# A change to a kernel

A Trainium2 kernel in raw Bass. Each change is traced through the code before it is run; then its result is given, and at the end why.

## The inputs

From the reference program:

~~~python
kernel_name = 'mk_prb_d1_jaxref_r4_970e04'
~~~

The reference program's inputs, by name, type and shape:

~~~text
L0_attn_x: float32 [8, 1024, 256]
L0_attn_q: float32 [256]
L0_attn_k: float32 [256]
L0_attn_log_decay: float32 [16]
L0_attn_norm_weight: float32 [256]
L0_attn_o_w: float32 [256, 256]
L0_ffn_w_gate: float32 [8, 256]
L0_ffn_w1: float32 [8, 256, 128]
L0_ffn_w2: float32 [8, 128, 256]
L0_ffn_w3: float32 [8, 256, 128]
L0_ffn_sw1: float32 [256, 256]
L0_ffn_sw2: float32 [256, 256]
L0_ffn_sw3: float32 [256, 256]
L0_ffn_expert_bias: float32 [8]
~~~

## The kernel

This version passes the check below. Parts that the changes do not touch are left out, as marked.

~~~python
import concourse.bass as bass
from concourse import mybir
from contextlib import ExitStack
P = 128
TOKENS, DIM = 8192, 256
KC = DIM // P
TILE = 512
HALF = TILE // 2
TT = TILE // P
NT = TOKENS // TILE
NB = NT // 2
NTT = TOKENS // P
E = 8
GRP = 4
HID = 128
TOPK = 2
ROWT = TOPK * NTT
FIRST_ROW_TILE = NT // 2
RPT = ROWT // (NT - FIRST_ROW_TILE)
ROW_TILES = NT - FIRST_ROW_TILE
RG = 4
PAIRS = E * E
LN_EPS, RMS_EPS = 1e-5, 1e-6
CLOCK_PRODUCTS = 16
FAR = 1e38
LEAST = 1.1754944e-38
C_IDENT, C_HEADS, C_THR8, C_THR4, C_POS, C_IOTA, C_PAIR = 0, 128, 256, 320, 336, 464, 472
C_END = 473
S_Q, S_K, S_NW, S_LD, S_EB, S_END = 0, 2, 4, 6, 8, 16
def build(nc, x, small, w_gate, w_up, w_down, w_o, w1, w2, w3, consts, out):
    f32, f32r, bf16 = mybir.dt.float32, mybir.dt.float32r, mybir.dt.bfloat16
    ALU = mybir.AluOpType
    ACT = mybir.ActivationFunctionType
    AX = mybir.AxisListType
    V, G, A, T = nc.vector, nc.gpsimd, nc.scalar, nc.tensor
    x_v = x.rearrange("(n p) d -> p n d", p=P)
    out_v = out.rearrange("(n p) d -> p n d", p=P)
    codes_dram = nc.dram_tensor("row_codes", (ROWT, P), bf16, kind="Internal").ap()
    ctx = ExitStack()
    with ctx:
        def sb(name, shape, dt=f32):
            return ctx.enter_context(nc.sbuf_tensor(name, shape, dt))
        def bank(name):
            return ctx.enter_context(nc.psum_tensor(name, [P, 512], f32))
        def sem(name):
            return ctx.enter_context(nc.semaphore(name))
        x_sb = sb("x_sb", [P, NTT, DIM])
        e_sb = sb("e_sb", [P, KC, TOKENS])
        raw_up = e_sb[:, 0, 1024:2048].rearrange("p (k n) -> p k n", k=KC)
        raw_down = e_sb[:, 0, 2048:2560].rearrange("p (k n) -> p k n", k=KC)
        raw_o = e_sb[:, 0, 2560:3072].rearrange("p (k n) -> p k n", k=KC)
        raw_gate = e_sb[:, 0, 3072:3072 + KC * E].rearrange("p (k n) -> p k n", k=KC)
        w1_sb = e_sb[:, 0, 4096:6144].rearrange("p (k g h) -> p k g h", k=KC, g=E)
        w3_sb = e_sb[:, 1, 4096:6144].rearrange("p (k g h) -> p k g h", k=KC, g=E)
        w2_sb = e_sb[:, 0, 0:E * DIM].rearrange("p (g d) -> p g d", g=E)
        codes_bc = e_sb[:, 1, 0:RPT * P].bitcast(bf16).rearrange("p (u n) -> p u n", u=2)
        xn = sb("xn", [P, 2, TT, DIM])
        xh = sb("xh", [P, 2, KC, TILE], f32r)
        xl = sb("xl", [P, 2, KC, TILE], f32r)
        act_out = sb("act_out", [P, 2, TILE])
        hh = sb("hh", [P, 2, 2, TILE], f32r)
        hl = sb("hl", [P, 2, 2, TILE], f32r)
        sq = sb("sq", [P, KC, TILE])
        gate_rows = sq[0:2 * E, 1, :]
        ssq_rows = sq[:, 0, 0:P]
        pair_hot_t = [t[:, :, :, :].rearrange("p a b n -> p (a b n)") for t in (hh, hl)]
        pair_w = [xn[:, u, :, :].rearrange("p a (b g e) -> p (a b) g e", g=E, e=E) for u in (0, 1)]
        wup_h = sb("wup_h", [P, KC, 512], f32r)
        wup_l = sb("wup_l", [P, KC, 512], f32r)
        wdn_h = sb("wdn_h", [P, KC, DIM], f32r)
        wdn_l = sb("wdn_l", [P, KC, DIM], f32r)
        wo_h = sb("wo_h", [P, KC, DIM], f32r)
        wo_l = sb("wo_l", [P, KC, DIM], f32r)
        wg_hl = sb("wg_hl", [P, KC, 2, E], f32r)
        cst = sb("cst", [P, C_END])
        ident = cst[:, C_IDENT:C_IDENT + P]
        heads = cst[:, C_HEADS:C_HEADS + P]
        thr8 = cst[:, C_THR8:C_THR8 + 64].rearrange("p (j i) -> p j i", j=E)
        thr4 = cst[:, C_THR4:C_THR4 + 16].rearrange("p (j i) -> p j i", j=GRP)
        pos = cst[:, C_POS:C_POS + ROWT]
        iota = cst[:, C_IOTA:C_IOTA + E]
        pair_no = cst[:, C_PAIR:C_PAIR + 1]
        par = sb("par", [P, S_END])
        ones = sb("ones", [P, P])
        lam = sb("lam", [P, KC])
        qk = sb("qk", [P, KC])
        c_col = sb("c_col", [P, KC])
        o_scale = sb("o_scale", [P, KC])
        stats = sb("stats", [P, TT, 6])
        mean_var = sb("mean_var", [P, TT, 2])
        var_eps = sb("var_eps", [P, 2, TT])
        neg_mean = sb("neg_mean", [P, 2, TT])
        rstd = sb("rstd", [P, 2, TT])
        shift = sb("shift", [P, 2, TT])
        power = sb("power", [P, E])
        ms = sb("ms", [P, NTT])
        rms = sb("rms", [P, NTT])
        logit = sb("logit", [P, E, E])
        top = sb("top", [P, E])
        prob = sb("prob", [P, E, E])
        total = sb("total", [P, E])
        score = sb("score", [P, E, E])
        gscore = sb("gscore", [P, E, GRP])
        grank = sb("grank", [P, E, GRP])
        diff = sb("diff", [P, E, E, E])
        flat_diff = diff[:, :, :, :].rearrange("p t j i -> p (t j i)")
        gdiff = flat_diff[:, 0:E * GRP * GRP].rearrange("p (t j i) -> p t j i", t=E, j=GRP)
        scaled_pick = flat_diff[:, 0:2 * E * E].rearrange("p (r e) -> p r e", e=E)
        rank = sb("rank", [P, E, E])
        pick = sb("pick", [P, ROWT, E], bf16)
        pick_w = sb("pick_w", [P, ROWT, E])
        row_w = sb("row_w", [P, ROWT])
        row_e = sb("row_e", [P, ROWT])
        x8 = sb("x8", [P, KC, E])
        ab = sb("ab", [P, 3, PAIRS])
        a_hl = sb("a_hl", [P, HID], f32r)
        group_hot = sq[:, 0, :].bitcast(bf16).rearrange("p (j g) -> p j g", g=E)
        row_g = sq[:, 1, 0:ROWT]
        code = sq[:, 1, 128:128 + ROWT]
        a_t = sq[:, 1, 256:256 + HID]
        count = sb("count", [P, E])
        ends = sb("ends", [P, E])
        past = flat_diff.bitcast(bf16).rearrange("p (j g) -> p j g", g=E)
        code_t = sb("code_t", [P, P], bf16)
        row_w_now = sb("row_w_now", [P, 2, RPT])
        warm = sb("warm", [P, 1])
        h_sum = sb("h_sum", [P, PAIRS])
        tp = [bank("tp0"), bank("tp1")]
        up = [bank("up0"), bank("up1"), bank("up2")]
        dn = [bank("dn0"), bank("dn1")]
        misc = bank("misc")
        m_gate = misc[:, 0:2 * E * TT]
        m_ssq = misc[:, P:2 * P]
        m_ssq_rows = misc[:, 2 * P:3 * P]
        m_ab = misc[:, 256:256 + 2 * PAIRS + 7 * E]
        m_wide = misc[:, 384:512]
        att = [tp, dn]
        x_in = [sem("x_in0"), sem("x_in1")]
        small_in, bias_in, cst_in = sem("small_in"), sem("bias_in"), sem("cst_in")
        x_first = sem("x_first")
        up_in, gate_in, w13_in = sem("up_in"), sem("gate_in"), sem("w13_in")
        down_in, o_in = sem("down_in"), sem("o_in")
        w2_in = sem("w2_in")
        codes_out = sem("codes_out")
        codes_in = [sem("codes_in0"), sem("codes_in1")]
        stored = sem("stored")
        ones_set = sem("ones_set")
        setup = sem("setup")
        decay_exp, power_set, qk_sum = sem("decay_exp"), sem("power_set"), sem("qk_sum")
        params = sem("params")
        o_scaled = sem("o_scaled")
        w_hi, w_lo = sem("w_hi"), sem("w_lo")
        stat_step = sem("stat_step")
        ln_stats = sem("ln_stats")
        rstd_step, rstd_ready = sem("rstd_step"), sem("rstd_ready")
        xn_ready = sem("xn_ready")
        tp_ready = sem("tp_ready")
        xh_ready, xl_ready = sem("xh_ready"), sem("xl_ready")
        e_ready = sem("e_ready")
        up_ready = sem("up_ready")
        silu_ready, h_ready = sem("silu_ready"), sem("h_ready")
        hh_ready, hl_ready = sem("hh_ready"), sem("hl_ready")
        sq_ready, sq_added = sem("sq_ready"), sem("sq_added")
        gate_ready, gate_sb = sem("gate_ready"), sem("gate_sb")
        ssq_ready, ssq_sb = sem("ssq_ready"), sem("ssq_sb")
        misc_ready = sem("misc_ready")
        ms_read, logit_read = sem("ms_read"), sem("logit_read")
        dn_ready, y_ready = sem("dn_ready"), sem("y_ready")
        route = sem("route")
        exp_ready = sem("exp_ready")
        rms_ready = sem("rms_ready")
        x8_ready, ab_read = sem("x8_ready"), sem("ab_read")
        eh_ready, el_ready = sem("eh_ready"), sem("el_ready")
        att_ready = sem("att_ready")
        o_ready = sem("o_ready")
        place = sem("place")
        count_ready, code_ready, code_tr = sem("count_ready"), sem("code_ready"), sem("code_tr")
        a_tr, a_ready = sem("a_tr"), sem("a_ready")
        code_sb = sem("code_sb")
        hot_ready, pair_w_ready = sem("hot_ready"), sem("pair_w_ready")
        roww_ready = sem("roww_ready")
        gathered = sem("gathered")
        row_silu = sem("row_silu")
        reduced = sem("reduced")
        zeros_set = sem("zeros_set")
        h_pairs, routed, first8_ready = sem("h_pairs"), sem("routed"), sem("first8_ready")
        ROUTE_STEPS = 21
        def token_tile(i, t):
            return x_sb[:, bass.ds(TT * i + t, 1), :].rearrange("p a d -> p (a d)")
        block = ctx.enter_context(nc.Block())
        @block.sync
        def _(sp):
            sp.dma_start(x_sb[:, 0:2, :], x_v[:, 0:2, :]).then_inc(x_first, 16)
            sp.dma_start(x_sb[:, 2:TT, :], x_v[:, 2:TT, :]).then_inc(x_in[0], 16)
            sp.dma_start(par[:, 0:S_EB], small[:, 0:S_EB]).then_inc(small_in, 16)
            sp.dma_start(x_sb[:, TT:2 * TT, :], x_v[:, TT:2 * TT, :]).then_inc(x_in[1], 16)
            for k in range(KC):
                sp.dma_start(w1_sb[:, k, :, :], w1[:, k * P:(k + 1) * P, :].rearrange("g p h -> p g h"))\
                    .then_inc(w13_in, 16)
                sp.dma_start(w3_sb[:, k, :, :], w3[:, k * P:(k + 1) * P, :].rearrange("g p h -> p g h"))\
                    .then_inc(w13_in, 16)
            sp.dma_start(raw_down, w_down.rearrange("(k p) n -> p k n", p=P)).then_inc(down_in, 16)
            sp.dma_start(raw_o, w_o.rearrange("(k p) n -> p k n", p=P)).then_inc(o_in, 16)
            sp.dma_start(par[:, S_EB:S_END], small[0:1, S_EB:S_END].to_broadcast([P, E])).then_inc(bias_in, 16)
            with sp.Fori(1, NB) as b:
                for u in range(2):
# ... lines 207 to 213 left out
            def store(i):
                sp.wait_ge(o_ready, TT * i + TT)
                sp.dma_start(out_v[:, bass.ds(TT * i, TT), :],
                             x_sb[:, bass.ds(TT * i, TT), :]).then_inc(stored, 16)
# ... lines 218 to 224 left out
            for u in range(2):
                sp.dma_start(codes_bc[:, u, :], codes_dram[RPT * u:RPT * (u + 1), :]
                             .rearrange("(o j) n -> o (j n)", o=1).to_broadcast([P, RPT * P]))\
                    .then_inc(codes_in[u], 16)
            with sp.Fori(3, FIRST_ROW_TILE) as i:
                store(i)
            sp.dma_start(w2_sb, w2.rearrange("g h d -> h g d")).then_inc(w2_in, 16)
            with sp.Fori(0, (NT - FIRST_ROW_TILE) // 2 - 1) as b:
                for u in range(2):
                    i = FIRST_ROW_TILE + 2 * b + u
                    sp.wait_ge(hot_ready, 2 * b + u + 1)
                    sp.dma_start(codes_bc[:, u, :],
                                 codes_dram[bass.ds(RPT * (2 * b + u + 2), RPT), :]
                                 .rearrange("(o j) n -> o (j n)", o=1).to_broadcast([P, RPT * P]))\
                        .then_inc(codes_in[u], 16)
                    store(i)
# ... lines 241 to 246 left out
        def _(pool):
            G.memset(power[:, :], -0.5).then_inc(power_set, 1)
            pool.wait_ge(power_set, 1)
            def token_scale(i, u):
                pool.wait_ge(ln_stats, 2 * i + 2)
                if not (isinstance(i, int) and i < 2):
                    pool.wait_ge(xn_ready, TT * (i - 1))
                G.tensor_tensor(rstd[:, u, :], var_eps[:, u, :], power[:, 0:TT], ALU.pow).then_inc(rstd_step, 1)
                pool.wait_ge(rstd_step, i + 1)
                G.tensor_tensor(shift[:, u, :], neg_mean[:, u, :], rstd[:, u, :], ALU.mult).then_inc(rstd_ready, 1)
            def sum_squares(i):
                pool.wait_ge(sq_ready, 2 * i + 2)
                G.tensor_tensor(sq[:, 0, :], sq[:, 0, :], sq[:, 1, :], ALU.add).then_inc(sq_added, 1)
            def h_lo(i, u, m):
                pool.wait_ge(hh_ready, 2 * i + m + 1)
                G.tensor_tensor(hl[:, u, m, :], act_out[:, m, :], hh[:, u, m, :].bitcast(f32),
                                ALU.subtract).then_inc(hl_ready, 1)
            def rms_factors(b):
                pool.wait_ge(ms_read, 2 * b + 2)
                at = bass.ds(E * b, E)
                G.tensor_tensor(rms[:, at], ms[:, at], power[:, :], ALU.pow).then_inc(rms_ready, 1)
            def weight_lo(lo, hi, raw, n):
                pool.wait_ge(w_hi, n)
                G.tensor_tensor(lo, raw, hi.bitcast(f32), ALU.subtract).then_inc(w_lo, 1)
            def batch(b, first=False, last=False):
                for u in range(2):
                    i = 2 * b + u
                    if not (first and u == 0):
                        sum_squares(i - 1)
                    if not last:
                        token_scale(i + 2, u)
                    h_lo(i, u, 0)
                    if u == 1 and not first:
                        rms_factors(b - 1)
                    if last and u == 1:
                        e_lo(0, 0)
                    if first and u == 0:
                        weight_lo(wdn_l[:, :, :], wdn_h[:, :, :], raw_down, 3)
                    elif first:
                        weight_lo(wo_l[:, :, :], wo_h[:, :, :], raw_o, 4)
                    h_lo(i, u, 1)
            def e_lo(i, u):
                for h in range(2):
                    half = slice(h * HALF, (h + 1) * HALF)
                    pool.wait_ge(eh_ready, 2 * i + h + 1)
                    G.tensor_tensor(xl[:, u, :, half], e_sb[:, :, bass.ds(TILE * i + h * HALF, HALF)],
                                    xh[:, u, :, half].bitcast(f32), ALU.subtract).then_inc(el_ready, 1)
# ... lines 294 to 313 left out
        def _(act):
# ... lines 315 to 319 left out
            def normalize(i, u):
                act.wait_ge(rstd_ready, i + 1)
                if not (isinstance(i, int) and i < 2):
                    act.wait_ge(tp_ready, 2 * i - 2)
                for t in range(TT):
                    A.activation(xn[:, u, t, :], token_tile(i, t), ACT.Identity, bias=shift[:, u, t:t + 1],
                                 scale=rstd[:, u, t:t + 1]).then_inc(xn_ready, 1)
            def x_hi(i, u):
                for k in range(KC):
                    act.wait_ge(tp_ready, 2 * i + k + 1)
                    A.activation(xh[:, u, k, :], tp[k][:, :], ACT.Copy).then_inc(xh_ready, 1)
            def silu(i, m, first=False):
                act.wait_ge(up_ready, 4 * i + 2 * m + 1)
                if not first:
                    act.wait_ge(hl_ready, 2 * i + m - 1)
                A.activation(act_out[:, m, :], up[2 * m][:, :], ACT.Silu).then_inc(silu_ready, 1)
            def h_hi(i, u, m, first=False):
                act.wait_ge(h_ready, 2 * i + m + 1)
                if not first:
                    act.wait_ge(dn_ready, 2 * i - 2)
                A.activation(hh[:, u, m, :], act_out[:, m, :], ACT.Copy).then_inc(hh_ready, 1)
            def gate_copy(i):
                act.wait_ge(gate_ready, i + 1)
                if not (isinstance(i, int) and i == 0):
                    act.wait_ge(sq_added, i)
                A.activation(gate_rows, up[1][0:2 * E, :], ACT.Copy).then_inc(gate_sb, 1)
            def ssq_copy(i):
                act.wait_ge(ssq_ready, i + 1)
                A.activation(ssq_rows, m_ssq_rows, ACT.Copy).then_inc(ssq_sb, 1)
            def squares(i):
                act.wait_ge(e_ready, 2 * i + 2)
                act.wait_ge(misc_ready, i + 1)
                for k in range(KC):
                    A.activation(sq[:, k, :], e_sb[:, k, bass.ds(TILE * i, TILE)], ACT.Square,
                                 scale=c_col[:, k:k + 1]).then_inc(sq_ready, 1)
            def router_exp(b):
                act.wait_ge(route, ROUTE_STEPS * b + 2)
                A.activation(prob[:, :, :], prob[:, :, :], ACT.Exp).then_inc(exp_ready, 1)
            def weight_hi(hi, raw):
                A.activation(hi, raw, ACT.Copy).then_inc(w_hi, 1)
            def down_weights():
                act.wait_ge(down_in, 16)
                weight_hi(wdn_h[:, :, :], raw_down)
            def output_weights():
                act.wait_ge(o_in, 16)
                act.wait_ge(params, 1)
                for k in range(KC):
                    A.activation(raw_o[:, k, :], raw_o[:, k, :], ACT.Copy, scale=o_scale[:, k:k + 1])\
                        .then_inc(o_scaled, 1)
                act.wait_ge(o_scaled, KC)
                weight_hi(wo_h[:, :, :], raw_o)
            def batch(b, first=False, last=False):
                for u in range(2):
                    i = 2 * b + u
                    silu(i, 0, first and u == 0)
                    if not (first and u == 0):
                        squares(i - 1)
                    if last and u == 1:
                        act.wait_ge(misc_ready, NT - 1)
                        e_hi_half(0, 0, 0)
                        e_hi_half(0, 0, 1)
                    else:
                        x_hi(i + 1, 1 - u)
                    if u == 0 and not first:
                        router_exp(b - 1)
                    else:
                        h_hi(i, u, 0, first)
                    silu(i, 1, first and u == 0)
                    if u == 0 and not first:
                        h_hi(i, u, 0)
                    if first:
                        (down_weights, output_weights)[u]()
                    gate_copy(i)
                    if not (first and u == 0):
                        ssq_copy(i - 1)
                    h_hi(i, u, 1, first)
                    if not last:
                        normalize(i + 2, u)
                    elif u == 1:
                        router_exp(b)
            def e_hi_half(i, u, h):
                A.activation(xh[:, u, :, h * HALF:(h + 1) * HALF], e_sb[:, :, bass.ds(TILE * i + h * HALF, HALF)],
                             ACT.Copy).then_inc(eh_ready, 1)
            def e_hi(i, u, h):
                act.wait_ge(att_ready, 2 * i + h - 3)
                e_hi_half(i, u, h)
            act.wait_ge(up_in, 16)
            weight_hi(wup_h[:, :, :], raw_up)
            normalize(0, 0)
            x_hi(0, 0)
            act.wait_ge(gate_in, 16)
            weight_hi(wg_hl[:, :, 0, :], raw_gate)
            normalize(1, 1)
            batch(0, first=True)
            with act.Fori(1, NB - 1) as b:
                batch(b)
            batch(NB - 1, last=True)
            act.wait_ge(misc_ready, NT)
            e_hi_half(1, 1, 0)
            e_hi_half(1, 1, 1)
            squares(NT - 1)
# ... lines 421 to 432 left out
            def rows(n, u, last=False):
                act.wait_ge(roww_ready, n + 1)
                for q in range(RPT // RG):
# ... lines 436 to 438 left out
                    for r in range(RG):
                        j = RG * q + r
                        A.activation(act_out[:, q % 2, r * HID:(r + 1) * HID],
                                     up[q % 2][:, r * HID:(r + 1) * HID], ACT.Silu,
                                     scale=row_w_now[:, u, j:j + 1]).then_inc(row_silu, 1)
                    if q < 2 and not last:
                        e_hi(FIRST_ROW_TILE + n + 1, 1 - u, q)
            with act.Fori(0, ROW_TILES // 2 - 1) as b:
# ... lines 447 to 451 left out
        def _(dve):
            at_setup = 0
            def done(ins):
                nonlocal at_setup
                at_setup += 1
                ins.then_inc(setup, 1)
                dve.wait_ge(setup, at_setup)
            def bn(i, tiles=range(TT)):
                for t in tiles:
                    V.bn_stats(stats[:, t, :], token_tile(i, t)).then_inc(stat_step, 1)
            def wait_bn(i):
                dve.wait_ge(stat_step, 2 * TT * i + TT)
            def aggregate(i):
                for t in range(TT):
                    V.bn_aggr(mean_var[:, t, :], stats[:, t, :]).then_inc(stat_step, 1)
            def finish_stats(i, u):
                dve.wait_ge(stat_step, 2 * TT * i + 2 * TT)
                if not (isinstance(i, int) and i < 2):
                    dve.wait_ge(rstd_ready, i - 1)
                V.tensor_scalar(var_eps[:, u, :], mean_var[:, :, 1], LN_EPS, None, ALU.add).then_inc(ln_stats, 1)
                V.tensor_scalar(neg_mean[:, u, :], mean_var[:, :, 0], -1.0, None, ALU.mult).then_inc(ln_stats, 1)
            def x_lo(i, u, k):
                dve.wait_ge(xh_ready, 2 * i + k + 1)
                V.tensor_tensor(xl[:, u, k, :], tp[k][:, :], xh[:, u, k, :].bitcast(f32),
                                ALU.subtract).then_inc(xl_ready, 1)
            def scan(i, u, k):
                if u:
                    dve.wait_ge(e_ready, 2 * i + k - 1)
                start = e_sb[:, k, bass.ds(TILE * i - 1, 1)] if u else 0.0
                V.tensor_tensor_scan(e_sb[:, k, bass.ds(TILE * i, TILE)], lam[:, k:k + 1].to_broadcast([P, TILE]),
                                     tp[k][:, :], start, ALU.mult, ALU.add).then_inc(e_ready, 1)
            def gate_mul(i, m):
                dve.wait_ge(silu_ready, 2 * i + m + 1)
                dve.wait_ge(up_ready, 4 * i + 2 * m + 2)
                V.tensor_tensor(act_out[:, m, :], act_out[:, m, :], up[1 - m][:, :], ALU.mult).then_inc(h_ready, 1)
            def add_shared(i, a):
                dve.wait_ge(dn_ready, 2 * i + a + 1)
                at = x_sb[:, bass.ds(TT * i + 2 * a, 2), :]
                V.tensor_tensor(at, dn[a][:, :].rearrange("p (t d) -> p t d", t=2), at, ALU.add).then_inc(y_ready, 1)
            def read_mean_square(i):
                dve.wait_ge(misc_ready, i + 2)
                V.tensor_scalar(ms[:, bass.ds(TT * i, TT)], m_ssq[:, 0:P:P // TT], 1.0 / DIM, RMS_EPS, ALU.mult, ALU.add)\
                    .then_inc(ms_read, 1)
            def read_logits(i, u):
                dve.wait_ge(misc_ready, i + 1)
                V.tensor_reduce(logit[:, TT * u:TT * u + TT, :],
                                m_gate.rearrange("p (t h e) -> p t e h", h=2, e=E), AX.X,
                                ALU.add).then_inc(logit_read, 1)
            def after(b, n):
                dve.wait_ge(route, ROUTE_STEPS * b + n)
            def over_experts(t):
                return t[:, :].unsqueeze(2).to_broadcast([P, E, E])
            def route_max(b):
                dve.wait_ge(logit_read, 2 * b + 2)
                V.tensor_reduce(top[:, :], logit[:, :, :], AX.X, ALU.max).then_inc(route, 1)
            def route_shift(b):
                after(b, 1)
                V.tensor_tensor(prob[:, :, :], logit[:, :, :], over_experts(top), ALU.subtract).then_inc(route, 1)
            def route_total(b):
                dve.wait_ge(exp_ready, b + 1)
                V.tensor_reduce(total[:, :], prob[:, :, :], AX.X, ALU.add).then_inc(route, 1)
            def route_invert(b):
                after(b, 3)
                V.reciprocal(total[:, :], total[:, :]).then_inc(route, 1)
            def route_prob(b):
                after(b, 4)
                V.tensor_tensor(prob[:, :, :], prob[:, :, :], over_experts(total), ALU.mult).then_inc(route, 1)
            def route_score(b):
                after(b, 5)
                V.tensor_tensor(score[:, :, :], prob[:, :, :],
                                par[:, S_EB:S_END].unsqueeze(1).to_broadcast([P, E, E]), ALU.add).then_inc(route, 1)
            score_pairs = score[:, :, :].rearrange("p t (g h) -> p t g h", h=2)
            def route_group_score(b):
                after(b, 6)
                V.tensor_tensor(gscore[:, :, :], score_pairs[:, :, :, 0], score_pairs[:, :, :, 1],
                                ALU.add).then_inc(route, 1)
            def route_group_diff(b):
                after(b, 7)
                V.tensor_tensor(gdiff, gscore[:, :, :].unsqueeze(2).to_broadcast([P, E, GRP, GRP]),
                                gscore[:, :, :].unsqueeze(3).to_broadcast([P, E, GRP, GRP]),
                                ALU.subtract).then_inc(route, 1)
            def route_group_before(b):
                after(b, 8)
                V.tensor_tensor(gdiff, gdiff, thr4.unsqueeze(1).to_broadcast([P, E, GRP, GRP]),
                                ALU.is_ge).then_inc(route, 1)
            def route_group_rank(b):
                after(b, 9)
                V.tensor_reduce(grank[:, :, :], gdiff, AX.X, ALU.add).then_inc(route, 1)
            def route_group_penalty(b):
                after(b, 10)
                V.tensor_scalar(grank[:, :, :], grank[:, :, :], 1.5, -FAR, ALU.is_gt, ALU.mult).then_inc(route, 1)
            def route_mask(b):
                after(b, 11)
                V.tensor_tensor(score_pairs, score_pairs,
                                grank[:, :, :].unsqueeze(3).to_broadcast([P, E, GRP, 2]), ALU.add).then_inc(route, 1)
            def route_diff(b):
                after(b, 12)
                V.tensor_tensor(diff[:, :, :, :], score[:, :, :].unsqueeze(2).to_broadcast([P, E, E, E]),
                                score[:, :, :].unsqueeze(3).to_broadcast([P, E, E, E]), ALU.subtract).then_inc(route, 1)
            def route_before(b):
                after(b, 13)
                V.tensor_tensor(diff[:, :, :, :], diff[:, :, :, :],
                                thr8.unsqueeze(1).to_broadcast([P, E, E, E]), ALU.is_ge).then_inc(route, 1)
            def route_rank(b):
                after(b, 14)
                V.tensor_reduce(rank[:, :, :], diff[:, :, :, :], AX.X, ALU.add).then_inc(route, 1)
            def rows_of(b):
                return bass.ds(2 * E * b, 2 * E)
            def choices(t, b):
                return t[:, rows_of(b), :].rearrange("p (t k) e -> p t k e", k=TOPK)
            def route_pick(b):
                after(b, 15)
                for k in range(TOPK):
                    V.tensor_scalar(choices(pick, b)[:, :, k, :], rank[:, :, :], float(k), None,
                                    ALU.is_equal).then_inc(route, 1)
            def route_pick_weight(b):
                after(b, 17)
                V.tensor_tensor(choices(pick_w, b), choices(pick, b),
                                prob[:, :, :].unsqueeze(2).to_broadcast([P, E, TOPK, E]), ALU.mult).then_inc(route, 1)
            def route_pick_number(b):
                after(b, 17)
                V.tensor_tensor(scaled_pick, pick[:, rows_of(b), :],
                                iota.unsqueeze(1).to_broadcast([P, 2 * E, E]), ALU.mult).then_inc(route, 1)
            def route_row_weight(b):
                after(b, 18)
                V.tensor_reduce(row_w[:, rows_of(b)], pick_w[:, rows_of(b), :], AX.X, ALU.add).then_inc(route, 1)
            def route_row_expert(b):
                after(b, 19)
                V.tensor_reduce(row_e[:, rows_of(b)], scaled_pick, AX.X, ALU.add).then_inc(route, 1)
            V.memset(ones[:, :], 1.0).then_inc(ones_set, 1)
            V.memset(h_sum[:, :], 0.0).then_inc(zeros_set, 1)
            dve.wait_ge(x_first, 16)
            bn(0, (0, 1))
            dve.wait_ge(x_in[0], 16)
            bn(0, (2, 3))
            wait_bn(0)
            aggregate(0)
            finish_stats(0, 0)
            dve.wait_ge(small_in, 16)
            done(V.tensor_tensor(qk[:, :], par[:, S_Q:S_Q + KC], par[:, S_K:S_K + KC], ALU.mult))
            dve.wait_ge(decay_exp, 1)
            done(V.tensor_scalar(lam[:, :], lam[:, :], 1.0, None, ALU.add))
            done(V.reciprocal(lam[:, :], lam[:, :]))
            dve.wait_ge(x_in[1], 16)
            bn(1)
            wait_bn(1)
            aggregate(1)
            finish_stats(1, 1)
            for k in range(KC):
                x_lo(0, 0, k)
            for k in range(KC):
                V.tensor_copy(x8[:, k, :], tp[k][:, 0:E]).then_inc(x8_ready, 1)
            for k in range(KC):
                scan(0, 0, k)
            dve.wait_ge(qk_sum, 1)
            done(V.tensor_copy(c_col[:, :], m_wide[:, 0:KC]))
            V.tensor_tensor(o_scale[:, :], c_col[:, :], par[:, S_NW:S_NW + KC], ALU.mult).then_inc(params, 1)
            dve.wait_ge(bias_in, 16)
            def read_tables():
                dve.wait_ge(misc_ready, 1)
                for a in range(2):
                    V.tensor_copy(ab[:, a, :], m_ab[:, 0:PAIRS]).then_inc(ab_read, 1)
                V.tensor_copy(ab[:, 2, :], m_ab[:, PAIRS:2 * PAIRS]).then_inc(ab_read, 1)
            def batch(b, first=False, last=False):
                r = b - 1
                i = 2 * b
                if not first:
                    read_mean_square(i - 2)
                    read_logits(i - 1, 1)
                    add_shared(i - 2, 0)
                    route_max(r)
                    add_shared(i - 2, 1)
                    route_shift(r)
                gate_mul(i, 0)
                if not last:
                    dve.wait_ge(x_in[0], 16 * (b + 2))
                    bn(i + 2)
                    wait_bn(i + 2)
                x_lo(i + 1, 1, 0)
                if not last:
                    aggregate(i + 2)
                    finish_stats(i + 2, 0)
                gate_mul(i, 1)
                x_lo(i + 1, 1, 1)
                scan(i + 1, 1, 0)
                scan(i + 1, 1, 1)
                if first:
                    read_tables()
                i = 2 * b + 1
                if not first:
                    read_mean_square(i - 2)
                read_logits(i - 1, 0)
                if not first:
# ... lines 645 to 695 left out
            def add_attention(i, u, tiles=range(TT)):
                for t in tiles:
                    if t % 2 == 0:
                        dve.wait_ge(att_ready, 2 * i + t // 2 + 1)
                    at = token_tile(i, t)
                    V.scalar_tensor_tensor(at, att[u][t // 2][:, (t % 2) * DIM:(t % 2 + 1) * DIM],
                                           rms[:, bass.ds(TT * i + t, 1)], at, ALU.mult, ALU.add).then_inc(o_ready, 1)
            last = NB - 1
            read_logits(NT - 1, 1)
# ... lines 705 to 742 left out
            dve.wait_ge(place, 2)
            V.tensor_tensor(past, pos.unsqueeze(2).to_broadcast([P, ROWT, E]),
                            ends[:, :].unsqueeze(1).to_broadcast([P, ROWT, E]), ALU.is_ge).then_inc(place, 1)
            add_attention(2, 0, (0, 1))
            dve.wait_ge(place, 3)
# ... lines 748 to 755 left out
            add_attention(3, 1, (1, 2, 3))
            V.tensor_tensor(group_hot, row_g.unsqueeze(2).to_broadcast([P, ROWT, E]),
                            iota.unsqueeze(1).to_broadcast([P, ROWT, E]), ALU.is_equal).then_inc(place, 1)
            dve.wait_ge(a_tr, 1)
            V.tensor_copy(a_t, m_wide).then_inc(place, 1)
            V.tensor_copy(a_hl[:, :], m_wide).then_inc(place, 1)
            add_attention(4, 0)
            dve.wait_ge(place, 7)
            V.tensor_tensor(a_hl[PAIRS:P, :], a_t[PAIRS:P, :], a_hl[PAIRS:P, :].bitcast(f32), ALU.subtract)\
                .then_inc(a_ready, 1)
            def row_operands(n, u, turn, first=False):
                rows = bass.ds(RPT * n, RPT)
                if not first:
                    dve.wait_ge(reduced, (RPT // RG) * (n - 1))
                dve.wait_ge(codes_in[u], 16 * turn + 16)
                V.tensor_scalar(pair_hot_t[u].bitcast(f32r), codes_bc[:, u, :], pair_no, None,
                                ALU.is_equal).then_inc(hot_ready, 1)
                V.tensor_copy(row_w_now[:, u, :], row_w[:, rows]).then_inc(roww_ready, 1)
                V.tensor_tensor(pair_w[u], group_hot[:, rows, :].unsqueeze(3).to_broadcast([P, RPT, E, E]),
                                pick_w[:, rows, :].unsqueeze(2).to_broadcast([P, RPT, E, E]),
                                ALU.mult).then_inc(pair_w_ready, 1)
            add_attention(5, 1)
# ... lines 778 to 788 left out
            dve.wait_ge(reduced, ROWT // RG)
            V.tensor_tensor(h_sum[:, :], up[2][:, 0:PAIRS], ab[:, 2, :], ALU.mult).then_inc(h_pairs, 1)
            add_attention(NT - 1, 1)
            dve.wait_ge(routed, 1)
            V.tensor_tensor(x_sb[0:E, 0, :], x_sb[0:E, 0, :], misc[0:E, 0:DIM], ALU.add).then_inc(first8_ready, 1)
        @block.tensor
        def _(pe):
            def parts(w_h, w_l, a_h, a_l):
                return [(w_h, a_h), (w_l, a_h), (w_h, a_l)]
            def first_transposes():
                for t in range(TT):
                    pe.wait_ge(xn_ready, t + 1)
                    for k in range(KC):
                        last = T.transpose(tp[k][:, t * P:(t + 1) * P], xn[:, 0, t, k * P:(k + 1) * P], ident)
                        if t == TT - 1:
                            last.then_inc(tp_ready, 1)
            def transposes(i, u):
                pe.wait_ge(xn_ready, TT * i + TT)
                pe.wait_ge(e_ready, 2 * i)
                for k in range(KC):
                    for t in range(TT):
                        last = T.transpose(tp[k][:, t * P:(t + 1) * P], xn[:, u, t, k * P:(k + 1) * P], ident)
                    last.then_inc(tp_ready, 1)
            def up_half(i, u, m, first=False):
                for n in range(2):
                    if m == 0 and n == 0:
                        if not first:
                            pe.wait_ge(h_ready, 2 * i)
                            pe.wait_ge(gate_sb, i)
                    if m == 1 and n == 1:
                        pe.wait_ge(silu_ready, 2 * i + 1)
                    to = up[(2 * m + n) % 3]
                    cols = slice(n * DIM + m * P, n * DIM + (m + 1) * P)
                    run = [(w[:, k, cols], a[:, u, k, :]) for w, a in parts(wup_h, wup_l, xh, xl) for k in range(KC)]
                    for j, (w, a) in enumerate(run):
                        if first and n == 0:
                            if j < KC:
                                pe.wait_ge(xh_ready, j + 1)
                            elif j == KC:
                                pe.wait_ge(w_lo, 1)
                            elif j >= 2 * KC:
                                pe.wait_ge(xl_ready, j - 2 * KC + 1)
                        elif m == 0 and n == 0 and j == 2 * KC:
                            pe.wait_ge(xl_ready, 2 * i + 2)
                        last = T.matmul(to[:, :], w, a, start=(j == 0), stop=(j == len(run) - 1))
                    last.then_inc(up_ready, 1)
            def gate(i, u):
                pe.wait_ge(h_ready, 2 * i + 1)
                run = [(wg_hl[:, k, :, :].rearrange("p h e -> p (h e)"), a[:, u, k, :])
                       for a in (xh, xl) for k in range(KC)]
                for j, (w, a) in enumerate(run):
                    last = T.matmul(up[1][0:2 * E, :], w, a, start=(j == 0), stop=(j == len(run) - 1))
                last.then_inc(gate_ready, 1)
            def gate_transposes():
                for t in range(TT):
                    last = T.transpose(m_gate[:, 2 * E * t:2 * E * t + 2 * E], gate_rows[:, t * P:(t + 1) * P],
                                       ident[0:2 * E, 0:2 * E])
                last.then_inc(misc_ready, 1)
            def ssq_transpose():
                return T.transpose(m_ssq, ssq_rows, ident)
            def square_sums():
                for t in range(TT):
                    last = T.matmul(m_ssq_rows[32 * t:32 * t + 32, :], ones[:, 0:32], sq[:, 0, t * P:(t + 1) * P],
                                    start=True, stop=True)
                last.then_inc(ssq_ready, 1)
            def wait_down(i, first=False):
                if first:
                    pe.wait_ge(w_lo, 3)
                pe.wait_ge(hl_ready, 2 * i + 2)
                if not first:
                    pe.wait_ge(y_ready, 2 * i)
            def down(u, t):
                tok = slice(t * P, (t + 1) * P)
                run = [(a[:, u, k, tok], w[:, k, :]) for w, a in parts(wdn_h, wdn_l, hh, hl) for k in range(KC)]
                for j, (a, w) in enumerate(run):
                    last = T.matmul(dn[t // 2][:, (t % 2) * DIM:(t % 2 + 1) * DIM], a, w,
                                    start=(j == 0), stop=(j == len(run) - 1))
                if t % 2:
                    last.then_inc(dn_ready, 1)
            def tables():
                pe.wait_ge(w13_in, 64)
                pe.wait_ge(x8_ready, 2)
                for a, w in enumerate((w1_sb, w3_sb)):
                    for g in range(E):
                        for k in range(KC):
                            at = PAIRS * a + E * g
                            T.matmul(m_ab[:, at:at + 8 * E].rearrange("p (r n) -> p r n", r=8), w[:, k, g, :],
                                     x8[:, k, :].unsqueeze(1).to_broadcast([P, 8, E]),
                                     start=(k == 0), stop=(k == KC - 1))
            def batch(b, first=False, last=False):
                for u in range(2):
                    i = 2 * b + u
                    up_half(i, u, 0, first and u == 0)
                    if not (last and u == 1):
                        transposes(i + 1, 1 - u)
                    up_half(i, u, 1)
                    if first and u == 0:
                        pe.wait_ge(w_lo, 2)
                        gate(i, u)
                        pe.wait_ge(setup, 4)
                        tables()
                        pe.wait_ge(gate_sb, 1)
                        gate_transposes()
                    else:
                        gate_at, transposes_at = (0, 2) if last and u == 1 else (2, TT)
                        for t in range(TT):
                            if t == gate_at:
                                pe.wait_ge(sq_added, i)
                                pe.wait_ge(logit_read, i)
                                if first:
                                    pe.wait_ge(ab_read, 3)
                                else:
                                    pe.wait_ge(ms_read, i - 1)
                                gate(i, u)
                                square_sums()
                            if t == 0:
                                wait_down(i - 1, first)
                            if t == transposes_at - 1:
                                pe.wait_ge(gate_sb, i + 1)
                                pe.wait_ge(ssq_sb, i)
                            down(1 - u, t)
                            if t == transposes_at - 1:
                                ssq_transpose()
                                gate_transposes()
            pe.wait_ge(ones_set, 1)
            for _ in range(CLOCK_PRODUCTS):
                T.matmul(up[2][:, 0:P], ones[:, :], ones[:, :], start=True, stop=True)
            pe.wait_ge(cst_in, 16)
            pe.wait_ge(setup, 1)
            T.matmul(m_wide[:, 0:KC], heads, qk[:, :], start=True, stop=True).then_inc(qk_sum, 1)
            first_transposes()
# ... lines 920 to 923 left out
            def attention(i, u, tiles=range(TT)):
                for t in tiles:
# ... lines 926 to 930 left out
                    run = [(a[:, u, k, tok], w[:, k, :]) for w, a in parts(wo_h, wo_l, xh, xl) for k in range(KC)]
                    for j, (a, w) in enumerate(run):
                        last = T.matmul(att[u][t // 2][:, (t % 2) * DIM:(t % 2 + 1) * DIM], a, w,
                                        start=(j == 0), stop=(j == len(run) - 1))
# ... lines 935 to 958 left out
            pe.wait_ge(code_ready, 1)
            T.transpose(m_wide, code, ident).then_inc(code_tr, 1)
            attention(4, 0, (2, 3))
            pe.wait_ge(code_sb, 1)
            T.transpose(m_wide, ab[:, 0:2, :].rearrange("p a c -> p (a c)"), ident).then_inc(a_tr, 1)
            for i in range(5, FIRST_ROW_TILE):
                attention(i, i % 2)
            def gather(n, u, q):
                for r in range(RG):
                    j = RG * q + r
                    last = T.matmul(up[q % 2][:, r * HID:(r + 1) * HID],
                                    pair_hot_t[u][:, j * P:(j + 1) * P], a_hl[:, :], start=True, stop=True)
                last.then_inc(gathered, 1)
            def reduce(n, u, q, last=False):
                pe.wait_ge(row_silu, RPT * n + RG * (q + 1))
                for r in range(RG):
                    j = RG * q + r
                    done = T.matmul(up[2][:, 0:PAIRS], act_out[:, q % 2, r * HID:(r + 1) * HID],
                                    pair_w[u][:, j, :, :].rearrange("p g e -> p (g e)"),
                                    start=False, stop=(last and r == RG - 1))
                done.then_inc(reduced, 1)
            def row_tile(n, u, last=False):
# ... lines 981 to 984 left out
                for q in range(banks):
                    reduce(n, u, q, last and q == banks - 1)
                    if q + 2 < banks:
                        gather(n, u, q + 2)
# ... lines 989 to 996 left out
            pe.wait_ge(zeros_set, 1)
            T.matmul(up[2][:, 0:PAIRS], ones[:, :], h_sum[:, :], start=True, stop=False)
            pe.wait_ge(a_ready, 1)
            pe.wait_ge(hot_ready, 1)
# ... lines 1001 to 1009 left out
            for g in range(E):
                last = T.matmul(misc[0:E, 0:DIM], h_sum[:, E * g:E * g + E], w2_sb[:, g, :],
                                start=(g == 0), stop=(g == E - 1))
            last.then_inc(routed, 1)
def constants():
# ... lines 1015 to 1024 left out
    c[:, C_IOTA:C_IOTA + E] = np.arange(E)
    c[:, C_PAIR] = p % PAIRS
    return c
def kernel(L0_attn_x, L0_attn_q, L0_attn_k, L0_attn_log_decay, L0_attn_norm_weight, L0_attn_o_w,
# ... lines 1029 to 1035 left out
    def columns(v):
        return np.asarray(v).reshape(KC, P).T
# ... lines 1038 to 1056 left out
    args = [nc.dram_tensor(n, a.shape, mybir.dt.from_np(a.dtype), kind="ExternalInput").ap()
            for n, a in arrays.items()]
    out = nc.dram_tensor("out", (TOKENS, DIM), mybir.dt.float32, kind="ExternalOutput").ap()
# ... lines 1060 to 1063 left out
~~~

## The check

Each version is built for the chip and then run in the instruction-level simulator with its race detector on. The run must end, and the outputs must be finite and agree with the reference within bounds. A version can fail by a data race, a semaphore race, a deadlock, NaN or inf, wrong values, a read of memory that it has not written, or a refusal by the build. The simulator fills memory that was never written with NaN and refuses most reads of bytes that still belong to an earlier tile.

## Change 1, to the kernel above

~~~diff
--- before.py
+++ after.py
@@ -63,6 +63,7 @@
         sq = sb("sq", [P, KC, TILE])
         gate_rows = sq[0:2 * E, 1, :]
         ssq_rows = sq[:, 0, 0:P]
+        ab_rows_sb = sq[:, 0, :]
         pair_hot_t = [t[:, :, :, :].rearrange("p a b n -> p (a b n)") for t in (hh, hl)]
         pair_w = [xn[:, u, :, :].rearrange("p a (b g e) -> p (a b) g e", g=E, e=E) for u in (0, 1)]
         wup_h = sb("wup_h", [P, KC, 512], f32r)
@@ -132,7 +133,7 @@
         m_gate = misc[:, 0:2 * E * TT]
         m_ssq = misc[:, P:2 * P]
         m_ssq_rows = misc[:, 2 * P:3 * P]
-        m_ab = misc[:, 256:256 + 2 * PAIRS + 7 * E]
+        ab_rows, ab_t = dn[0], dn[1][:, :].rearrange("p (g c e) -> p c g e", g=4, c=4)
         m_wide = misc[:, 384:512]
         att = [tp, dn]
         x_in = [sem("x_in0"), sem("x_in1")]
@@ -170,6 +171,7 @@
         exp_ready = sem("exp_ready")
         rms_ready = sem("rms_ready")
         x8_ready, ab_read = sem("x8_ready"), sem("ab_read")
+        ab_ready, ab_sb = sem("ab_ready"), sem("ab_sb")
         eh_ready, el_ready = sem("eh_ready"), sem("el_ready")
         att_ready = sem("att_ready")
         o_ready = sem("o_ready")
@@ -387,6 +389,9 @@
                     silu(i, 1, first and u == 0)
                     if u == 0 and not first:
                         h_hi(i, u, 0)
+                    if first and u == 0:
+                        act.wait_ge(ab_ready, 1)
+                        A.activation(ab_rows_sb, ab_rows[:, :], ACT.Copy).then_inc(ab_sb, 1)
                     if first:
                         (down_weights, output_weights)[u]()
                     gate_copy(i)
@@ -609,9 +614,9 @@
             dve.wait_ge(bias_in, 16)
             def read_tables():
                 dve.wait_ge(misc_ready, 1)
-                for a in range(2):
-                    V.tensor_copy(ab[:, a, :], m_ab[:, 0:PAIRS]).then_inc(ab_read, 1)
-                V.tensor_copy(ab[:, 2, :], m_ab[:, PAIRS:2 * PAIRS]).then_inc(ab_read, 1)
+                for slot, a in enumerate((0, 0, 1)):
+                    V.tensor_copy(ab[:, slot, :].rearrange("p (c g e) -> p c g e", c=2, g=4),
+                                  ab_t[:, 2 * a:2 * a + 2, :, 0:E]).then_inc(ab_read, 1)
             def batch(b, first=False, last=False):
                 r = b - 1
                 i = 2 * b
@@ -868,13 +873,16 @@
             def tables():
                 pe.wait_ge(w13_in, 64)
                 pe.wait_ge(x8_ready, 2)
-                for a, w in enumerate((w1_sb, w3_sb)):
-                    for g in range(E):
-                        for k in range(KC):
-                            at = PAIRS * a + E * g
-                            T.matmul(m_ab[:, at:at + 8 * E].rearrange("p (r n) -> p r n", r=8), w[:, k, g, :],
-                                     x8[:, k, :].unsqueeze(1).to_broadcast([P, 8, E]),
-                                     start=(k == 0), stop=(k == KC - 1))
+                for k in range(KC):
+                    for c in range(4):
+                        w = (w1_sb, w3_sb)[c // 2]
+                        last = T.matmul(ab_rows[32 * c:32 * c + E, :], x8[:, k, :],
+                                        w[:, k, 4 * (c % 2):4 * (c % 2) + 4, :].rearrange("p g h -> p (g h)"),
+                                        start=(k == 0), stop=(k == KC - 1))
+                last.then_inc(ab_ready, 1)
+            def tables_transposes():
+                for g in range(4):
+                    T.transpose(dn[1][:, g * P:(g + 1) * P], ab_rows_sb[:, g * P:(g + 1) * P], ident)
             def batch(b, first=False, last=False):
                 for u in range(2):
                     i = 2 * b + u
@@ -883,10 +891,12 @@
                         transposes(i + 1, 1 - u)
                     up_half(i, u, 1)
                     if first and u == 0:
+                        tables()
                         pe.wait_ge(w_lo, 2)
                         gate(i, u)
+                        pe.wait_ge(ab_sb, 1)
+                        tables_transposes()
                         pe.wait_ge(setup, 4)
-                        tables()
                         pe.wait_ge(gate_sb, 1)
                         gate_transposes()
                     else:
~~~

### Trace

1. The hunks in order:
   - Adds `ab_rows_sb = sq[:, 0, :]`, a [128, 512] fp32 SBUF view.
   - Replaces `m_ab` (in `misc`) by `ab_rows = dn[0]` and `ab_t`, a view of `dn[1]` with g=4, c=4, e=32.
   - Adds semaphores `ab_ready` and `ab_sb`.
   - ACT in `batch(0, first=True)`, u=0: wait `ab_ready` 1, copy `ab_rows[:, :]` to `ab_rows_sb`, increment `ab_sb`.
   - DVE `read_tables`: three copies from `ab_t` into `ab` slots 0, 1, 2.
   - PE `tables()`: 8 matmuls into `dn[0]`, the last raising `ab_ready`; new `tables_transposes()` makes 4 transposes into `dn[1]`.
   - PE batch: `tables()` moves before `wait_ge(w_lo, 2)`, and `wait_ge(ab_sb, 1)` plus the transposes follow `gate`.

2. Are the matmul shapes legal? The stationary operand is `x8[:, k, :]`, [128, 8] fp32. The moving operand is `w[:, k, 4*(c%2):4*(c%2)+4, :]`, 4*128 = 512 fp32 columns. The output `ab_rows[32 * c:32 * c + E, :]` is 8 partitions by 512 columns, one whole 2 KiB bank. Start partitions are 0, 32, 64 and 96. The shapes match and each output fits one bank.

3. Do four open groups in one bank disturb each other? Order: k=0 with c=0,1,2,3 and start true, then k=1 with c=0..3 and start false. The Trainium skill's PSUM page says that start clears the written bits of the bank only in the quadrants written. Group c owns quadrant c, so the k=1 product for c=0 finds its bits set and adds. The sums are sound for the eight partitions of each group.

4. Is the index map right? For c=0, `w1_sb` groups 0..3; c=1, `w1_sb` groups 4..7; c=2 and 3, the same halves of `w3_sb`. Transpose g takes columns g*128..g*128+127, so `dn[1][h, 128*g + 32*c + e]` holds token e, group 4*(c%2)+g, hidden h. For a=0 the reader takes c=0,1 and writes `(c g e)`, index 32*c+8*g+e, which is 8*group+e, as the old `E * g` placement gave. For a=1 it takes c=2,3 into slot 2. The last trip, c=3, g=3, e=7, goes to 63. The layout agrees.

5. Can the moved waits deadlock? PE reaches `tables()` after `up_half(0, 0, 1)`; that needs `silu_ready` 1, from ACT's `silu(0, 0)`. `tables()` then needs `w13_in` 64 (four DMAs, 16 each) and `x8_ready` 2, raised by DVE before its first scan. ACT waits for `ab_ready` after `silu(0, 1)`, which needs `up_ready` 3, already issued by PE. PE next needs `w_lo` 2, then `gate` needs `h_ready` 1. `wait_ge(ab_sb, 1)` is met by the ACT copy, which precedes `down_weights` and `gate_copy`. Some pool and ACT start lines are left out, but `w_hi` for `wg_hl` is issued before ACT's batch. No printed wait forms a cycle.

6. Is `sq[:, 0, :]` safe from overwriting? The next ACT writer is `squares(0)` in u=1; it waits `misc_ready` 1. That increment is on `gate_transposes`, later than `tables_transposes` on PE, whose matmuls complete in program order. `gate_rows` is `sq[0:16, 1, :]`, separate bytes. That hazard is closed by `act.wait_ge(misc_ready, i + 1)`.

7. Are the two `dn` banks released before `down`? ACT finishes reading `dn[0]` before PE passes `pe.wait_ge(ab_sb, 1)`; `down(0, 0)` comes later. DVE reads `dn[1]` after `misc_ready` 1 and raises `ab_read` to 3. In u=1, `gate_at` is 2, so `pe.wait_ge(ab_read, 3)` precedes `down(0, 2)`, the first one into `dn[1]`. PE writes `dn[1]` while ACT has only `dn[0]`, so no bank collision appears.

8. Who writes the bytes of `ab_rows[:, :]` before ACT reads them? The ACT operand covers partitions 0..127. `tables()` writes 0..7, 32..39, 64..71 and 96..103: 32 partitions of 128. The other 96, namely 8..31, 40..63, 72..95 and 104..127, need another writer.

9. Is there such a writer? `dn` is written by `down`, whose first call is in u=1 of the first batch, behind `wait_down(0, first)`. The attention bank `att[1] = dn` is used after the batches. Before batch 0, PE's printed work goes to `up[2]` (`CLOCK_PRODUCTS`), `m_wide` in `misc`, and `tp`. The printed DVE memsets go to `ones` and `h_sum`. No printed line seeds `dn[0]`; the omitted start-up lines cannot be relied upon for one.

10. Do the matmuls fill the rest of a quadrant? The PSUM page says that inactive partitions of a written quadrant get their bit set while their data is untouched. A set bit is not data, so rows 8..31 still carry the initial fill. By contrast `square_sums` uses `ones[:, 0:32]` and fills all 32 rows of each quadrant before `ssq_copy` reads 128 partitions.

11. Does ignoring those columns later make it harmless? `ab_t[..., 0:E]` skips e = 8..31, so a pure data move would keep the NaN columns out of `ab`. However, the ACT copy has already read the unwritten PSUM bytes as its input, and `tables_transposes` feeds `ab_rows_sb` in all 128 partitions to PE. The Trainium skill's TensorE page describes the transpose as a MATMUL, `in.T @ identity`; if it really multiplies, with the contraction over rows, NaN times 0 would spoil every output element. Either way the unwritten read precedes any use of the result.

12. Weighing. The layout, flags, waits and bank handover hold. The read of 96 never-written partitions in `A.activation(ab_rows_sb, ab_rows[:, :], ACT.Copy)` occurs on every schedule, in the first batch. The expected failure is that read of unwritten PSUM; its downstream form could be NaN in the tables and outputs. A simulator that tolerates the copy and moves transposed data exactly would leave a smaller chance of passing.

Verdict before the run: it reads memory that it has not written, or goes out of bounds (chance of passing: 14 in 100).

### Result

The version read memory that it had not written, or went out of bounds.

~~~text
RuntimeError: Attempt to read data for psum tensor dn0 (id: 6) accessed memory that's partially uninitialized
~~~

## Trying a fix

Steps 8 to 10 found this fault. The message names `dn0`, which is `dn[0]`, alias `ab_rows`; it gives no partition numbers. The repair tried here is to give the 96 remaining partitions finite data before the ACT copy. A DVE memset does so without more SBUF, and `x8_ready` orders it before `tables()`.

~~~diff
--- before.py
+++ after.py
@@ -586,4 +586,5 @@
             V.memset(ones[:, :], 1.0).then_inc(ones_set, 1)
             V.memset(h_sum[:, :], 0.0).then_inc(zeros_set, 1)
+            V.memset(dn[0][:, :], 0.0).then_inc(x8_ready, 1)
             dve.wait_ge(x_first, 16)
             bn(0, (0, 1))
@@ -873,5 +874,5 @@
             def tables():
                 pe.wait_ge(w13_in, 64)
-                pe.wait_ge(x8_ready, 2)
+                pe.wait_ge(x8_ready, 3)
                 for k in range(KC):
                     for c in range(4):
~~~

The memset fills the whole bank, and PE cannot start `tables()` until it and both `x8` copies have finished. Matmuls with start true overwrite the eight rows per quadrant, so the zeros do not enter the sums; the other rows transpose to unused zero columns. `dn[1]` is filled by four transposes. The remaining risk is a left-out wait on `x8_ready`, or a later fault in the handover of `sq` or `dn` that the first error hid. Chance of passing: 88 in 100.

The patched version passed the check.

The run confirms that zeroing `dn[0]` before the matmuls removes the unwritten read, with the left-out lines raising no objection to `x8_ready` 3; the patched version was not run on a chip. It is a cure: the padding rows now hold defined zeros through the copy and the transposes. The change is kept whole. The price is one DVE memset of a bank ahead of `bn(0, (0, 1))`. `dn[1]` needs none, since four transposes fill it.

## Why change 1 failed

An evacuating copy may cover only partitions that something has written. The rule comes from the check; the Trainium skill's PSUM page adds that inactive partitions of a written quadrant keep their old data.

Before the change, `w[:, k, g, :]`, 128 columns, was the stationary operand, so each product filled all 128 partitions of its columns in `m_ab`.

Harm on a chip is unclear. Stale PSUM bytes would pass through the transposes. Under the TensorE page's `out = in.T @ identity` a stale NaN or inf could spread, while finite values would not matter.

The trace in hindsight. Step 8 decided it, and its count holds. Step 10 rightly refused to take set bits for data.

Step 9 rested partly on left-out start-up lines; the message settles that nothing there fills the whole of `dn0` before it is read. Step 5 also left some Pool and ACT lines unseen. The group flags of step 3, the index map of step 4 and the bank handover of step 7 stand unchanged in the patched version, whose pass supports them in the simulator only. Step 11's spread of NaN through the transposes stays open: the first run stopped at a read of `dn0`, and the patched version has no unwritten rows to spread.

To carry over. When matmul outputs are packed at 32-partition offsets in one PSUM bank, count the partitions each one writes against those the evacuating copy reads, even where a later view drops the padding. Any partition left over needs another write ordered before the copy, as the memset gives here, or has to be kept out of the copy.
